# A change to a kernel

A Trainium2 kernel in raw Bass. Each change is traced through the code before it is run; then its result is given, and at the end why.

## The inputs

From the reference program:

~~~python
kernel_name = 'mk_decoder_postln_d1_seqx_r4_5ae26f'
~~~

The reference program's inputs, by name, type and shape:

~~~text
x: float32 [16, 112, 256]
ctx_768: float32 [16, 375, 192]
L0_attn_Wq: float32 [256, 256]
L0_attn_Wk: float32 [256, 64]
L0_attn_Wv: float32 [256, 64]
L0_attn_Wo: float32 [256, 256]
L0_xattn_Wq: float32 [256, 1024]
L0_xattn_Wk: float32 [192, 1024]
L0_xattn_Wv: float32 [192, 1024]
L0_xattn_Wout: float32 [1024, 256]
L0_xattn_bout: float32 [256]
L0_ffn_W1: float32 [1024, 256]
L0_ffn_b1: float32 [1024]
L0_ffn_W2: float32 [256, 1024]
L0_ffn_b2: float32 [256]
~~~

## The kernel

This version passes the check below. Parts that the changes do not touch are left out, as marked.

~~~python
from contextlib import ExitStack
import concourse.bass as bass
from concourse import mybir
F32 = mybir.dt.float32
F16 = mybir.dt.float16
ALU = mybir.AluOpType
ACT = mybir.ActivationFunctionType
AX = mybir.AxisListType
P = 128
NB, T, D = 16, 112, 256
NT = NB * T
NH_S, NG, DH_S = 16, 4, 16
NJ = NH_S // NG
DPAD = 32
SC, CD = 375, 192
NKEY = NB * SC
NH, DH = 8, 128
INNER = NH * DH
FF = 4 * D
LN_EPS = 1e-5
WSCALE = 32.0
KT = 125
NKT = NKEY // KT
GT = 4
NGRP = NKT // GT
QB = 256
NQB = NT // QB
QT = QB // P
KC = 500
NKC = NKEY // KC
QC = 448
NQC = NT // QC
VW = 2 * DH + 1
KPAD = 16
SIM_SCALE = 1.5 * DH ** -0.5
LIFT = 5.545177444479562 / SIM_SCALE
WA_Q, WA_K, WA_V = 0, NJ * P, NJ * P + P
WA_N = WA_V + NG * DH_S
CH = 1000
def build(nc, xT, x, WA, Wo, ctxT, Wq, Wk, Wv, Wout, bout, W1T, b1, W2T, b2, o_dram, out):
    with ExitStack() as top:
# ... lines 42 to 45 left out
        def credit(eng, s, n):
            eng.sem_inc(s, n)
        psum = top.enter_context(nc.psum_tensor("psum", [P, 8, 512], F32))
# ... lines 49 to 59 left out
        def counted(eng, start, end, step):
            return eng.Fori(start, end - step + 1, step)
        def chain(eng, s):
            n = [0]
            def run(ins):
                n[0] += 1
                ins.then_inc(s, 1)
                eng.wait_ge(s, n[0])
            return run
        def layer_norm(tag, to_dram=False):
            s_agg, s_sq, s_r = sem(tag + "agg"), sem(tag + "sqrt"), sem(tag + "rstd")
            s_n, s_t, s_hi, s_lo, s_cp = [sem(tag + n) for n in ("norm", "tr", "hi", "lo", "copy")]
            s_st = [sem(f"{tag}store{r}") for r in range(2)]
            with nc.Block() as block:
                @block.vector
                def _(v):
# ... lines 76 to 83 left out
                    def low(b, r):
                        v.wait_ge(s_hi, b + r + 1)
                        v.tensor_tensor(yT_lo[:, :, bass.ds((b + r) * T, T)],
                                        psum[:, r, 0:2 * T].rearrange("p (k t) -> p k t", k=2),
                                        yT_hi[:, :, bass.ds((b + r) * T, T)],
                                        ALU.subtract).then_inc(s_lo, 1)
                    def normalise(b):
                        for r in range(2):
# ... lines 92 to 96 left out
                            v.tensor_scalar(norm_buf[r][:, :], res[:, b + r, :], meanvar[:, b + r, 0:1],
                                            rstd[:, bass.ds(b + r, 1)], ALU.subtract, ALU.mult).then_inc(s_n, 1)
# ... lines 99 to 110 left out
                def _(a):
                    a.wait_ge(s_agg, NB + 1)
                    a.activation(rstd[:, :], rstd[:, :], ACT.Sqrt).then_inc(s_sq, 1)
                    if not to_dram:
                        with counted(a, 0, NB, 2) as b:
                            for r in range(2):
                                a.wait_ge(s_t, b + r + 3)
                                a.activation(yT_hi[:, :, bass.ds((b + r) * T, T)],
                                             psum[:, r, 0:2 * T].rearrange("p (k t) -> p k t", k=2),
                                             ACT.Copy).then_inc(s_hi, 1)
# ... lines 121 to 143 left out
                def _(sp):
# ... lines 145 to 148 left out
                    with counted(sp, 0, NB, 2) as b:
                        for r in range(2):
                            sp.wait_ge(s_n, b + r + 1)
                            sp.dma_start(out[bass.ds((b + r) * T, T), :], norm_buf[r][:, :]).then_inc(
# ... lines 153 to 155 left out
        with ExitStack() as ab:
# ... lines 157 to 161 left out
            wkv = {n: [sb(ab, f"w{n}_{part}", [P, INNER], F16) for part in ("hi", "lo", "s_hi", "s_lo")]
                   for n in "kv"}
            with ExitStack() as pa:
# ... lines 165 to 173 left out
                q_hi = sb(pa, "q_hi", [P, NJ, NT], F16)
                q_lo = sb(pa, "q_lo", [P, NJ, NT], F16)
# ... lines 176 to 194 left out
                tasks = [[(lambda st: st[:, :, 0:INNER], Wq.rearrange("(k p) n -> p k n", p=P))],
# ... lines 196 to 199 left out
                with nc.Block() as block:
                    @block.sync
                    def _(sp):
# ... lines 203 to 206 left out
                        for i, task in enumerate(tasks):
                            if i >= 2:
                                sp.wait_ge(s_staged, i - 1)
                            for dst, src in task:
                                sp.dma_start(dst(stage[i % 2]), src).then_inc(s_stage[i % 2], 16)
                    @block.gpsimd
                    def _(g):
# ... lines 214 to 223 left out
                        for i, task in enumerate(tasks):
# ... lines 225 to 234 left out
                            elif i in (1, 2):
                                hi, lo, s_hi, s_lo = wkv["kv"[i - 1]]
# ... lines 237 to 241 left out
                            elif i == 3:
                                hi, lo = [w[:, :, :].rearrange("p h n -> p (h n)") for w in (wout_hi, wout_lo)]
                                run(g.tensor_copy(hi, flat))
                                run(g.tensor_tensor(lo, flat, hi, ALU.subtract))
                            else:
                                c0 = (i - 4) * CH
                                hi, lo, s = [t[:, c0:c0 + CH] for t in (ctx_hi, ctx_lo, ctx_s)]
# ... lines 249 to 255 left out
                    def _(pe):
                        pe.wait_ge(s_split, 4)
                        with pe.Fori(0, NQC) as c:
                            cols = bass.ds(c * QC, QC)
# ... lines 260 to 297 left out
                        def weighted_v(b, r):
# ... lines 299 to 305 left out
                            mm.then_inc(s_av, 1)
# ... lines 307 to 341 left out
                    def _(a):
                        with a.Fori(0, NQC) as c:
                            cols = bass.ds(c * QC, QC)
                            for j in range(NJ):
                                a.wait_ge(s_pj, c * 6 + j + 1)
                                a.activation(q_hi[:, j, cols], psum[:, j, 0:QC], ACT.Copy,
                                             scale=1 / WSCALE).then_inc(s_ph, 1)
                            a.wait_ge(s_pj, c * 6 + NJ + 1)
                            a.wait_ge(s_prep, 2)
                            for g in range(NG):
                                rows32 = slice(g * DPAD, (g + 1) * DPAD)
                                a.activation(kb_hi[rows32, g, cols], psum[rows32, NJ, 0:QC], ACT.Copy,
                                             scale=1 / WSCALE).then_inc(s_ph, 1)
                        def exps(b, r):
                            u = b * 2 + r
                            a.wait_ge(s_sub, u + 3)
                            a.wait_ge(s_T, u + 1)
                            a.activation(prob[r][:, :, :], shifted[r][:, :, :], ACT.Exp,
                                         scale=DH_S ** -0.5).then_inc(s_exp, 1)
                        def copy_probT(b, r):
                            u = b * 2 + r
                            a.wait_ge(s_T, u + 3)
                            a.wait_ge(s_av, u + 1)
                            a.activation(probT[r][:, :, :].rearrange("p (c h) t -> p c (h t)", c=2),
                                         psum[0:T, 4:6, 0:4 * T], ACT.Copy).then_inc(s_ptc, 1)
                        def copy_attT(b):
                            a.wait_ge(s_at, b + 2)
                            a.activation(attT[:, :, :], psum[:, 7, 0:2 * T].rearrange("p (k t) -> p k t", k=2),
                                         ACT.Copy).then_inc(s_atc, 1)
# ... lines 371 to 387 left out
                    def _(v):
# ... lines 389 to 394 left out
                        v.tensor_scalar(wa_hi[:, :, :], wa32[:, :, :], WSCALE, None, ALU.mult).then_inc(s_split, 1)
                        v.wait_ge(s_split, 2)
                        v.tensor_tensor(yT_lo[:, :, :], x32[:, :, :], yT_hi[:, :, :],
                                        ALU.subtract).then_inc(s_split, 1)
                        v.scalar_tensor_tensor(wa_lo[:, :, :], wa32[:, :, :], WSCALE, wa_hi[:, :, :],
                                               ALU.mult, ALU.subtract).then_inc(s_split, 1)
                        credit(v, s_pl, 9)
                        v.wait_ge(s_prep, 3)
                        with v.Fori(0, NQC) as c:
                            cols = bass.ds(c * QC, QC)
                            for j in range(NJ):
                                v.wait_ge(s_ph, c * 8 + j + 1)
                                v.scalar_tensor_tensor(q_lo[:, j, cols], psum[:, j, 0:QC], 1 / WSCALE,
                                                       q_hi[:, j, cols], ALU.mult, ALU.subtract).then_inc(s_pl, 1)
                            for g in range(NG):
                                rows32 = slice(g * DPAD, (g + 1) * DPAD)
                                v.wait_ge(s_ph, c * 8 + NJ + g + 1)
                                v.scalar_tensor_tensor(kb_lo[rows32, g, cols], psum[rows32, NJ, 0:QC], 1 / WSCALE,
                                                       kb_hi[rows32, g, cols], ALU.mult,
                                                       ALU.subtract).then_inc(s_pl, 1)
                            v.wait_ge(s_pj, c * 6 + 6)
                            v.tensor_scalar(vs[:, bass.ds(c * 4, 4), :, 0:DH_S],
                                            psum[0:T, 5, 0:256].rearrange("p (b g d) -> p b g d", b=4, g=NG),
                                            1 / WSCALE, None, ALU.mult).then_inc(s_pl, 1)
                        def shift(b, r):
# ... lines 420 to 426 left out
                            for c in range(2):
                                ins = v.tensor_tensor(
                                    shifted[r][:, 4 * c:4 * c + 4, :],
                                    psum[0:T, 2 * r + c, 0:4 * T].rearrange("p (h t) -> p h t", h=4),
                                    mx[r][:, 4 * c:4 * c + 4].unsqueeze(2).broadcast_to([T, 4, T]), ALU.subtract)
                            ins.then_inc(s_sub, 1)
                        def normalise(b, r):
                            u = b * 2 + r
                            av = psum[0:T, 6, 0:8 * (DH_S + 1)].rearrange("p (h w) -> p h w", h=8)
                            v.wait_ge(s_av, u + 3)
# ... lines 437 to 439 left out
                            heads = att[:, :].rearrange("p (g j d) -> p j g d", g=NG, j=NJ)
                            for jj in range(2):
                                ins = v.tensor_tensor(
                                    heads[:, 2 * r + jj, :, :], av[:, 4 * jj:4 * jj + 4, 0:DH_S],
                                    rden[:, 4 * jj:4 * jj + 4].unsqueeze(2).broadcast_to([T, 4, DH_S]), ALU.mult)
                            ins.then_inc(s_nrm, 1)
# ... lines 446 to 464 left out
                        batch(0, first=True)
                        with v.Fori(1, NB - 1) as b:
                            batch(b)
                        batch(NB - 1, last=True)
                        residual(NB - 1)
            layer_norm("ln1_")
            with ExitStack() as pb:
                k_hi = sb(pb, "k_hi", [P, 2, NKEY + KPAD], F16)
                k_lo = sb(pb, "k_lo", [P, 2, NKEY + KPAD], F16)
                v_all = sb(pb, "v_all", [P, NKT, VW], F16)
                q_hi = sb(pb, "qx_hi", [P, 2, QB], F16)
                q_lo = sb(pb, "qx_lo", [P, 2, QB], F16)
                shifted = [sb(pb, f"sx{r}", [P, GT, QB], F32) for r in range(2)]
                e32 = [sb(pb, f"e32_{r}", [P, GT, QB], F32) for r in range(2)]
                e_hi = [sb(pb, f"e_hi{r}", [P, GT, QB], F16) for r in range(2)]
                e_lo = [sb(pb, f"e_lo{r}", [P, GT, QB], F16) for r in range(2)]
                part_max = sb(pb, "part_max", [P, QT, NKC], F32)
                row_max = sb(pb, "row_max", [P, QT], F32)
                diag = sb(pb, "diag", [P, QB], F32)
                max_b = sb(pb, "max_b", [P, QB], F32)
                o_buf = sb(pb, "o_buf", [P, QT, VW], F32)
                (s_init, s_part, s_qk, s_sub, s_e, s_hi, s_lo, s_av, s_oev, s_od, s_rm, s_dg) = [
                    sem("b_" + n) for n in ("init", "part", "qk", "sub", "e", "hi", "lo", "av", "oev",
                                            "od", "rm", "dg")]
                s_full = [sem(f"b_full{i}") for i in range(2)]
                s_free = [sem(f"b_free{i}") for i in range(2)]
                HG = NQB * NGRP
                LAST_QB = NQB - 1
                START, START_PARTS = (26, 24), 1 + NKC + NGRP
                MID, MID_PARTS = (15, 13), 3
                ENDING, ENDING_PARTS = (20, 18), 1 + NGRP
                MID7 = (14, 12)
                HEAD = [LAST_QB * MID[i] + ENDING[i] for i in range(2)]
                HEAD_PARTS = LAST_QB * MID_PARTS + ENDING_PARTS
                class Turns:
                    def __init__(self, banks=(0, 0), parts=0):
                        self.banks, self.parts = list(banks), parts
                        self.more, self.more_parts = [0, 0], 0
                    def bank(self, i):
                        self.more[i] += 1
                        return self.banks[i] + self.more[i]
# ... lines 506 to 511 stand in the diff
                def block_turns(h, qb, kind):
                    mid, parts = (MID, MID_PARTS) if kind in ("k", "v") else (MID7, 1)
# ... lines 514 to 547 stand in the diff
                            block_steps(h, qb, "k")
                        block_steps(h, LAST_QB, "v")
                    with eng.Fori(0, LAST_QB) as qb:
                        block_steps(NH - 1, qb, "m")
                    block_steps(NH - 1, LAST_QB, "")
                def start_tasks(eng, side):
                    t = Turns()
                    side(t, ("q", 0, 0), 0, 0, 0, 0)
                    with counted(eng, 0, NKC, 2) as c:
                        loop = Turns([1 + c // 2, c // 2], 1 + c)
                        for r in range(2):
                            side(loop, ("k", 1 - r, r), 0, 0, c, 0)
                    with counted(eng, 0, NGRP, 2) as c:
                        loop = Turns([7 + c // 2 * 3, 6 + c // 2 * 3], 1 + NKC + c)
                        for r in range(2):
                            for task in (("m", 0, c + r), ("m", 1, c + r), ("v", r, c + r)):
                                side(loop, task, 0, 0, 0, 0)
                    t = Turns([START[0] - 1, START[1]], START_PARTS)
                    side(t, ("b", 0, 0), 0, 0, 0, 0)
                with nc.Block() as block:
                    @block.tensor
                    def _(pe):
                        def scores(f, step, hp, np_, r):
                            pe.wait_ge(s_sub, f + 1)
                            for i in range(GT):
                                keys = bass.ds((step * GT + i) * KT, P)
                                for n, (k, q) in enumerate(((k_hi, q_hi), (k_hi, q_lo), (k_lo, q_hi))):
                                    mm = pe.matmul(psum[:, 2 * r + i // 2, (i % 2) * QB:(i % 2 + 1) * QB],
                                                   lhsT=k[:, hp, keys], rhs=q[:, np_, :],
                                                   start=(n == 0), stop=(n == 2))
                            mm.then_inc(s_qk, 1)
                        def attend(f, step, r, first=False, last=False):
                            pe.wait_ge(s_lo, f + 3)
                            for i in range(GT):
                                for t in range(QT):
                                    start, stop = first and i == 0, last and i == GT - 1
                                    hi, lo = (e_hi, VW), (e_lo, DH + 1)
                                    for n, (e, w) in enumerate((lo, hi) if stop else (hi, lo)):
                                        mm = pe.matmul(psum[:, 4 + t, 0:w], lhsT=e[r][0:KT, i, t * P:(t + 1) * P],
                                                       rhs=v_all[0:KT, step * GT + i, 0:w],
                                                       start=start and n == 0, stop=stop and n == 1)
                            mm.then_inc(s_av, 1)
                        def side(turns, task, h, n, k0, q0):
                            what, i, index = task
                            pe.wait_ge(s_free[i], turns.bank(i))
                            hd = bass.ds(h * DH, DH)
                            bank = psum[:, 6 + i, :]
                            if what == "q":
                                for x, (k, w, y) in enumerate([(k, w, y) for k in range(2) for w, y in (
                                        (wq_hi, yT_hi), (wq_hi, yT_lo), (wq_lo, yT_hi))]):
                                    mm = pe.matmul(bank[:, 0:QB], lhsT=w[:, k, hd], rhs=y[:, k, bass.ds(q0, QB)],
                                                   start=(x == 0), stop=(x == 5))
                            elif what == "k":
                                whi, wlo, wshi, wslo = wkv["k"]
                                for x, (w, y) in enumerate(((whi, ctx_hi), (whi, ctx_lo), (wlo, ctx_hi),
                                                            (wshi, ctx_s), (wslo, ctx_s))):
                                    mm = pe.matmul(bank[:, 0:KC], lhsT=w[:, hd],
                                                   rhs=y[:, bass.ds((k0 + index) * KC, KC)],
                                                   start=(x == 0), stop=(x == 4))
                            elif what == "v":
                                whi, wlo, wshi, wslo = wkv["v"]
                                for g in range(GT):
                                    keys = bass.ds((index * GT + g) * KT, P)
                                    for x, (y, w) in enumerate(((ctx_hi, whi), (ctx_hi, wlo), (ctx_lo, whi),
                                                                (ctx_s, wshi), (ctx_s, wslo))):
                                        mm = pe.matmul(bank[:, g * DH:(g + 1) * DH], lhsT=y[:, keys],
                                                       rhs=w[:, hd], start=(x == 0), stop=(x == 4))
                            elif what == "m":
                                mm = pe.matmul(bank[:, 0:KC], lhsT=q_hi[:, n & 1, i * P:(i + 1) * P],
                                               rhs=k_hi[:, h & 1, bass.ds(index * KC, KC)], start=True, stop=True)
                            else:
                                pe.wait_ge(s_dg, n + 1)
                                mm = pe.matmul(bank[:, 0:QB], lhsT=ones[:, :], rhs=diag[:, :],
                                               start=True, stop=True)
                            mm.then_inc(s_full[i], 1)
                        def block_steps(h, qb, kind):
                            n = h * NQB + qb
                            f0 = n * NGRP
                            turns = block_turns(h, qb, kind)
                            h1, q1 = (h + 1, 0) if kind == "v" else (h, qb * QB + QB)
                            def sides(tasks):
                                for task in tasks:
                                    side(turns, task, h + 1 if task[0] == "k" else h1, n + 1, qb * 2, q1)
                            def step(s, r, before, between, after):
                                sides(before)
                                if isinstance(s, int) and s >= NGRP - 2:
                                    if kind:
                                        scores(f0 + s + 2, s + 2 - NGRP, h1 & 1, (n + 1) & 1, r)
                                else:
                                    scores(f0 + s + 2, s + 2, h & 1, n & 1, r)
                                sides(between)
                                first = isinstance(s, int) and s == 0
                                if first:
                                    pe.wait_ge(s_oev, n + 1)
                                attend(f0 + s, s, r, first, isinstance(s, int) and s == NGRP - 1)
                                sides(after)
                            walk(pe, turns, kind, step)
                        credit(pe, s_av, 2)
                        pe.wait_ge(s_init, 4)
                        start_tasks(pe, side)
                        for i in range(2):
                            pe.wait_ge(s_free[i], START[i] + (1 if i else 0))
                        scores(0, 0, 0, 0, 0)
                        scores(1, 1, 0, 0, 1)
                        heads(pe, block_steps)
                    @block.scalar
                    def _(a):
                        def exps(f, r):
                            a.wait_ge(s_sub, f + 3)
                            a.wait_ge(s_lo, f + 1)
                            a.activation(e32[r][0:KT, :, :], shifted[r][0:KT, :, :], ACT.Exp,
                                         scale=SIM_SCALE).then_inc(s_e, 1)
# ... lines 660 to 704 stand in the diff
                            v.wait_ge(s_qk, f + 1)
                            v.wait_ge(s_hi, f + 1)
                            for c in range(2):
                                ins = v.tensor_tensor(
                                    shifted[r][0:KT, 2 * c:2 * c + 2, :],
# ... lines 710 to 733 stand in the diff
                                ins = v.tensor_reduce(part_max[:, i, one], bank[:, 0:KC], AX.X, ALU.max)
                            else:
                                v.wait_ge(s_free[0], number)
                                v.wait_ge(s_free[1], turns.banks[1] + turns.more[1] + 1)
                                v.tensor_reduce(row_max[:, :], part_max[:, :, :], AX.X, ALU.max).then_inc(s_rm, 1)
                                v.wait_ge(s_rm, n + 1)
                                v.tensor_tensor(diag[:, :].rearrange("p (t q) -> p t q", t=QT),
                                                ident[:, :].unsqueeze(1).broadcast_to([P, QT, P]),
                                                row_max[:, :].unsqueeze(2).broadcast_to([P, QT, P]),
                                                ALU.mult).then_inc(s_dg, 1)
                                v.wait_ge(s_full[i], number)
                                ins = v.tensor_scalar(max_b[:, :], bank[:, 0:QB], -LIFT, None, ALU.add)
                            ins.then_inc(s_free[i], 1)
                            if what == "b":
                                v.wait_ge(s_free[i], number + 1)
                        def block_steps(h, qb, kind):
                            n = h * NQB + qb
                            f0 = n * NGRP
                            turns = block_turns(h, qb, kind)
                            h1 = h + 1 if kind == "v" else h
                            def sides(tasks):
                                for task in tasks:
                                    side(turns, task, h + 1 if task[0] == "k" else h1, n + 1, qb * 2, 0)
                            def step(s, r, before, between, after):
                                sides(before)
                                spread = [t for t in between if t[0] == "b"]
                                sides(spread)
                                if kind or not (isinstance(s, int) and s >= NGRP - 2):
                                    shift(f0 + s + 2, r)
                                sides([t for t in between if t[0] != "b"])
                                sides(after)
                            walk(v, turns, kind, step)
                        credit(v, s_sub, 2)
                        for i in range(2):
                            credit(v, s_free[i], 1)
                        for t in (k_hi, k_lo):
                            v.memset(t[:, :, NKEY:NKEY + KPAD], 0.0).then_inc(s_init, 1)
                        v.memset(v_all[:, :, DH:DH + 1], 1.0).then_inc(s_init, 1)
                        v.memset(part_max[:, :, :], 0.0).then_inc(s_init, 1)
                        v.wait_ge(s_init, 4)
                        start_tasks(v, side)
                        shift(0, 0)
                        shift(1, 1)
                        heads(v, block_steps)
                    @block.gpsimd
                    def _(g):
                        credit(g, s_lo, 2)
                        with counted(g, 0, NH * HG, 2) as f:
                            for r in range(2):
                                g.wait_ge(s_hi, f + (r + 3))
                                g.tensor_tensor(e_lo[r][0:KT, :, :], e32[r][0:KT, :, :], e_hi[r][0:KT, :, :],
                                                ALU.subtract).then_inc(s_lo, 1)
                    @block.sync
                    def _(sp):
                        credit(sp, s_od, 16)
                        with sp.Fori(0, NH) as h:
                            with sp.Fori(0, NQB) as qb:
                                sp.wait_ge(s_oev, h * NQB + qb + 2)
                                sp.dma_start(o_dram[bass.ds(qb * QB, QB), bass.ds(h * VW, VW)].rearrange(
                                    "(t p) w -> p t w", p=P), o_buf[:, :, :]).then_inc(s_od, 16)
                        sp.wait_ge(s_od, NH * NQB * 16 + 16)
        with ExitStack() as cd:
# ... lines 796 to 800 left out
            with ExitStack() as pc:
                w32 = [sb(pc, f"w32_{i}", [P, 2 * FF], F32) for i in range(2)]
                below = [sb(pc, f"below{i}", [P, 2 * FF], F32) for i in range(2)]
                scale, above_of, below_of = [sb(pc, n, [P, 2], F32) for n in ("scale", "above_of", "below_of")]
                sum_p = sb(pc, "sum_p", [P, 2], F32)
                raw = [sb(pc, f"raw{r}", [T, NH, VW], F32) for r in range(2)]
                o_sum = [sb(pc, f"o_sum{r}", [T, NH, DH], F32) for r in range(2)]
                rden = [sb(pc, f"rden_c{r}", [T, NH], F32) for r in range(2)]
                oT_hi = [sb(pc, f"oT_hi{r}", [P, NH, T], F16) for r in range(2)]
                oT_lo = [sb(pc, f"oT_lo{r}", [P, NH, T], F16) for r in range(2)]
                s_w, s_bias, s_b1, s_b2 = sem("c_w"), sem("c_bias"), sem("c_b1"), sem("c_b2")
                s_raw = [sem(f"c_raw{r}") for r in range(2)]
                (s_below, s_ab, s_tot, s_t, s_seed, s_rd, s_sum, s_on, s_tr, s_hi, s_lo, s_wp, s_add, s_bn) = [
                    sem("c_" + n) for n in ("below", "ab", "tot", "t", "seed", "rd", "sum", "on", "tr", "hi", "lo",
                                            "wp", "add", "bn")]
                with nc.Block() as block:
                    @block.sync
                    def _(sp):
                        def load_raw(b):
                            for r in range(2):
                                sp.wait_ge(s_on, b + (r + 1))
                                sp.dma_start(raw[r][:, :, :].rearrange("p h w -> p (h w)"),
                                             o_dram[bass.ds((b + r) * T, T), :]).then_inc(s_raw[r], 16)
# ... lines 824 to 831 left out
                        with counted(sp, 2, NB, 2) as b:
# ... lines 833 to 836 left out
                    def _(g):
                        def add_parts(b):
                            for r in range(2):
                                g.wait_ge(s_raw[r], b * 8 + 16)
                                g.wait_ge(s_tr, b + (r + 1))
                                g.tensor_tensor(o_sum[r][:, :, :], raw[r][:, :, 0:DH], raw[r][:, :, DH + 1:VW],
# ... lines 843 to 845 left out
                        with g.Fori(0, NB) as b:
                            g.tensor_tensor(res[:, b, :], res[:, b, :], bout_b[:, :], ALU.add).then_inc(s_seed, 1)
                        with counted(g, 2, NB, 2) as b:
# ... lines 849 to 854 left out
                    def _(v):
# ... lines 856 to 860 left out
                        def thresholds():
                            v.wait_ge(s_tot, 1)
                            v.tensor_scalar(scale[:, :], psum[:, 7, 0:2], 1.0 / (D * FF), 1e-8,
                                            ALU.mult, ALU.max).then_inc(s_t, 1)
                            v.wait_ge(s_t, 1)
                            v.tensor_scalar(above_of[:, :], scale[:, :], 0.5, None, ALU.mult).then_inc(s_t, 1)
                            v.tensor_scalar(below_of[:, :], scale[:, :], -0.5, None, ALU.mult).then_inc(s_t, 1)
                        def ternary():
                            for i in range(2):
                                v.wait_ge(s_below, i + 1)
                                wt = (w1t, w2t)[i][:, :, :].rearrange("p k n -> p (k n)")
                                v.scalar_tensor_tensor(wt, w32[i][:, :], above_of[:, i:i + 1], below[i][:, :],
                                                       ALU.is_gt, ALU.subtract).then_inc(s_ab, 1)
                        def normalise(b, r):
                            v.wait_ge(s_raw[r], b * 8 + 16)
                            v.reciprocal(rden[r][:, :], raw[r][:, :, DH]).then_inc(s_rd, 1)
                            v.wait_ge(s_rd, b + (r + 1))
                            v.wait_ge(s_sum, b + (r + 1))
                            v.tensor_tensor(o_sum[r][:, :, :], o_sum[r][:, :, :],
                                            rden[r][:, :].unsqueeze(2).broadcast_to([T, NH, DH]),
                                            ALU.mult).then_inc(s_on, 1)
                        def low(b, r):
                            v.wait_ge(s_hi, b + (r + 1))
                            v.tensor_tensor(oT_lo[r][:, :, :].rearrange("p (c h) t -> p c (h t)", c=2),
                                            psum[:, 2 * r:2 * r + 2, 0:4 * T],
                                            oT_hi[r][:, :, :].rearrange("p (c h) t -> p c (h t)", c=2),
                                            ALU.subtract).then_inc(s_lo, 1)
                        def residual(b, r):
                            v.wait_ge(s_wp, b + (r + 3))
                            v.scalar_tensor_tensor(res[:, b + r, :], psum[0:T, 4 + r, 0:D], 1 / WSCALE,
                                                   res[:, b + r, :], ALU.mult, ALU.add).then_inc(s_add, 1)
# ... lines 892 to 914 left out
                    def _(a):
                        with counted(a, 0, NB, 2) as b:
                            for r in range(2):
                                a.wait_ge(s_tr, b + (r + 3))
                                a.wait_ge(s_wp, b + (r + 1))
                                a.activation(oT_hi[r][:, :, :].rearrange("p (c h) t -> p c (h t)", c=2),
                                             psum[:, 2 * r:2 * r + 2, 0:4 * T], ACT.Copy).then_inc(s_hi, 1)
# ... lines 922 to 951 left out
            with ExitStack() as pd:
# ... lines 953 to 958 left out
                with nc.Block() as block:
                    @block.tensor
                    def _(pe):
                        credit(pe, s_f2, NI)
                        with pe.Fori(0, NQC) as c:
                            cols = bass.ds(c * QC, QC)
# ... lines 965 to 987 left out
                    def _(v):
# ... lines 989 to 991 left out
                        with v.Fori(0, NQC) as c:
                            v.wait_ge(s_f2, c * NI + NI)
                            for f in range(NF):
# ... lines 995 to 997 left out
                                v.tensor_tensor(hT_lo[:, f, :], h32[f % 2][:, :], hT_hi[:, f, :],
                                                ALU.subtract).then_inc(s_hl, 1)
# ... lines 1000 to 1038 left out
~~~

## The check

Each version is built for the chip and then run in the instruction-level simulator with its race detector on. The run must end, and the outputs must be finite and agree with the reference within bounds. A version can fail by a data race, a semaphore race, a deadlock, NaN or inf, wrong values, a read of memory that it has not written, or a refusal by the build. The simulator fills memory that was never written with NaN and refuses most reads of bytes that still belong to an earlier tile.

## Change 1, to the kernel above

~~~diff
--- before.py
+++ after.py
@@ -506,6 +506,10 @@
                     def part(self):
                         self.more_parts += 1
                         return self.parts + self.more_parts
+                    def save(self):
+                        return self.banks, self.parts, list(self.more), self.more_parts
+                    def restore(self, saved):
+                        self.banks, self.parts, self.more, self.more_parts = saved
                     def skip(self, banks, parts):
                         self.banks = [self.banks[i] + banks[i] for i in range(2)]
                         self.parts = self.parts + parts
@@ -514,34 +518,42 @@
                     return Turns([START[i] + h * HEAD[i] + qb * mid[i] for i in range(2)],
                                  START_PARTS + h * HEAD_PARTS + qb * parts)
                 def walk(eng, turns, kind, step):
-                    if not kind:
-                        early = [[], [], [], []]
+                    def m(bank, piece):
+                        return [("m", bank, piece)]
+                    def v(bank, tile_group):
+                        return [("v", bank, tile_group)] if kind == "v" else []
+                    q, spread = [("q", 0, 0)], [("b", 0, 0)]
+                    if kind == "v":
+                        early = [(q, [], v(1, 0)), (m(0, 0), m(1, 0), v(0, 1)),
+                                 (m(1, 1), m(0, 1), v(1, 2)), (m(0, 2), m(1, 2), v(0, 3))]
+                    elif kind == "k":
+                        early = [(q, [("k", 1, 0)], []), ([("k", 0, 1)], m(1, 0), m(0, 0)),
+                                 (m(1, 1), m(0, 1), []), (m(1, 2), m(0, 2), [])]
                     else:
-                        early = [[("k", 1, 0)] if kind == "k" else [],
-                                 ([("k", 0, 1)] if kind == "k" else []) + [("m", 0, 0), ("m", 1, 0)],
-                                 [("m", 0, 1), ("m", 1, 1)], [("m", 0, 2), ("m", 1, 2)]]
+                        early = [(q, [], []), ([], m(0, 0), m(1, 0)),
+                                 (m(0, 1), m(1, 1), []), (m(0, 2), m(1, 2), [])]
                     for s in range(4):
-                        tasks = early[s] + ([("v", s % 2, s)] if kind == "v" else [])
-                        only_v = tasks[:1] == [("v", s % 2, s)]
-                        step(s, s % 2, [("q", 0, 0)] if s == 0 and kind else [],
-                             [] if only_v else tasks[:1], tasks if only_v else tasks[1:])
-                    pairs = 3
-                    with eng.Fori(0, pairs) as j:
-                        done = (turns.banks, turns.parts, list(turns.more), turns.more_parts)
-                        per = [0, 0] if not kind else [4, 4] if kind == "v" else [3, 3]
-                        per_parts = 2 if kind == "v" else 0
-                        turns.skip([j * per[0], j * per[1]], j * per_parts)
-                        for r in range(2):
-                            s, p = j * 2 + (4 + r), j * 3 + 3
-                            tasks = [("m", 0, p), ("m", 1, p), ("m", 0, p + 1)] if r == 0 else \
-                                [("m", 1, p + 1), ("m", 0, p + 2), ("m", 1, p + 2)]
-                            v = [("v", r, s)] if kind == "v" else []
-                            step(s, r, [], tasks[:1] if kind else [], (tasks[1:] if kind else []) + v)
-                        turns.banks, turns.parts, turns.more, turns.more_parts = done
-                        turns.skip([pairs * n for n in per], pairs * per_parts)
-                    for s in (10, 11):
-                        step(s, s % 2, [], [("b", 0, 0)] if s == 10 and kind else [],
-                             [("v", s % 2, s)] if kind == "v" else [])
+                        step(s, s % 2, *(early[s] if kind else ([], [], [])))
+                    trips = 3
+                    per = [0, 0] if not kind else [4, 4] if kind == "v" else [3, 3]
+                    per_parts = 2 if kind == "v" else 0
+                    with eng.Fori(0, trips) as j:
+                        saved = turns.save()
+                        turns.skip([j * n for n in per], j * per_parts)
+                        s, p = j * 2 + 4, j * 3 + 3
+                        if kind == "v":
+                            step(s, 0, m(1, p), m(0, p), m(1, p + 1) + v(0, s))
+                            step(s + 1, 1, m(1, p + 2), m(0, p + 1), v(1, s + 1) + m(0, p + 2))
+                        elif kind:
+                            step(s, 0, m(1, p), m(0, p), m(1, p + 1))
+                            step(s + 1, 1, m(0, p + 1), m(1, p + 2), m(0, p + 2))
+                        else:
+                            step(s, 0, [], [], [])
+                            step(s + 1, 1, [], [], [])
+                        turns.restore(saved)
+                    turns.skip([trips * n for n in per], trips * per_parts)
+                    step(10, 0, [], spread if kind else [], v(1, 10))
+                    step(11, 1, [], [], v(0, 11))
                 def heads(eng, block_steps):
                     with eng.Fori(0, NH - 1) as h:
                         with eng.Fori(0, LAST_QB) as qb:
@@ -660,45 +672,20 @@
                             a.wait_ge(s_av, f + 1)
                             a.activation(e_hi[r][0:KT, :, :], shifted[r][0:KT, :, :], ACT.Exp,
                                          scale=SIM_SCALE).then_inc(s_hi, 1)
-                        def side(turns, task, h, n, k0, q0):
-                            what, i, index = task
-                            number = turns.bank(i)
-                            if what not in "qkv":
-                                return
-                            if what == "q":
-                                dst, src = q_hi[:, n & 1, :], psum[:, 6 + i, 0:QB]
-                            elif what == "k":
-                                dst = k_hi[:, h & 1, bass.ds((k0 + index) * KC, KC)]
-                                src = psum[:, 6 + i, 0:KC]
-                            else:
-                                dst = v_all[0:KT, bass.ds(index * GT, GT), 0:DH]
-                                src = psum[0:KT, 6 + i, :].rearrange("p (g d) -> p g d", g=GT)
-                            a.wait_ge(s_full[i], number)
-                            a.activation(dst, src, ACT.Copy, scale=1 / WSCALE).then_inc(s_part, 1)
-                        def block_steps(h, qb, kind):
-                            n = h * NQB + qb
-                            f0 = n * NGRP
-                            turns = block_turns(h, qb, kind)
-                            h1 = h + 1 if kind == "v" else h
-                            def sides(tasks):
-                                for task in tasks:
-                                    side(turns, task, h + 1 if task[0] == "k" else h1, n + 1, qb * 2, 0)
-                            def step(s, r, before, between, after):
-                                sides(before)
-                                if kind or not (isinstance(s, int) and s >= NGRP - 2):
-                                    exps(f0 + s + 2, r)
-                                sides(between)
-                                sides(after)
-                            walk(a, turns, kind, step)
-                            a.wait_ge(s_av, f0 + NGRP + 2)
+                        def block_steps(n, groups):
+                            with counted(a, 2, groups, 2) as s:
+                                for r in range(2):
+                                    exps(n * NGRP + s + r, r)
+                            a.wait_ge(s_av, n * NGRP + NGRP + 2)
                             a.wait_ge(s_od, n * 16 + 16)
                             a.activation(o_buf[:, :, :], psum[:, 4:6, 0:VW], ACT.Copy).then_inc(s_oev, 1)
                         credit(a, s_hi, 2)
                         credit(a, s_oev, 1)
-                        start_tasks(a, side)
                         exps(0, 0)
                         exps(1, 1)
-                        heads(a, block_steps)
+                        with a.Fori(0, NH * NQB - 1) as n:
+                            block_steps(n, NGRP + 2)
+                        block_steps(NH * NQB - 1, NGRP)
                     @block.vector
                     def _(v):
                         def shift(f, r):
@@ -710,24 +697,25 @@
                                     psum[0:KT, 2 * r + c, :].rearrange("p (i q) -> p i q", i=2),
                                     max_b[0:KT, :].unsqueeze(1).broadcast_to([KT, 2, QB]), ALU.subtract)
                             ins.then_inc(s_sub, 1)
-                        def low(dst, src, hi):
-                            return v.scalar_tensor_tensor(dst, src, 1 / WSCALE, hi, ALU.mult, ALU.subtract)
+                        def split(turns, dst_hi, dst_lo, src):
+                            v.tensor_scalar(dst_hi, src, 1 / WSCALE, None, ALU.mult).then_inc(s_part, 1)
+                            v.wait_ge(s_part, turns.part())
+                            return v.scalar_tensor_tensor(dst_lo, src, 1 / WSCALE, dst_hi, ALU.mult, ALU.subtract)
                         def side(turns, task, h, n, k0, q0):
                             what, i, index = task
                             number = turns.bank(i)
                             bank = psum[:, 6 + i, :]
                             if what in "qkv":
-                                v.wait_ge(s_part, turns.part())
+                                v.wait_ge(s_full[i], number)
                             if what == "q":
-                                ins = low(q_lo[:, n & 1, :], bank[:, 0:QB], q_hi[:, n & 1, :])
+                                ins = split(turns, q_hi[:, n & 1, :], q_lo[:, n & 1, :], bank[:, 0:QB])
                             elif what == "k":
                                 cols = bass.ds((k0 + index) * KC, KC)
-                                ins = low(k_lo[:, h & 1, cols], bank[:, 0:KC], k_hi[:, h & 1, cols])
+                                ins = split(turns, k_hi[:, h & 1, cols], k_lo[:, h & 1, cols], bank[:, 0:KC])
                             elif what == "v":
                                 tiles4 = bass.ds(index * GT, GT)
-                                ins = low(v_all[0:KT, tiles4, DH + 1:VW],
-                                          psum[0:KT, 6 + i, :].rearrange("p (g d) -> p g d", g=GT),
-                                          v_all[0:KT, tiles4, 0:DH])
+                                ins = split(turns, v_all[0:KT, tiles4, 0:DH], v_all[0:KT, tiles4, DH + 1:VW],
+                                            psum[0:KT, 6 + i, :].rearrange("p (g d) -> p g d", g=GT))
                             elif what == "m":
                                 v.wait_ge(s_full[i], number)
                                 one = slice(index, index + 1) if isinstance(index, int) else bass.ds(index, 1)
~~~

### Trace

1. The hunks in order.
 - `Turns` gains `save` and `restore`, touching `banks`, `parts`, `more` and `more_parts`.
 - `walk` is rewritten. It changes which side task (`q`,`k`,`v`,`m`,`b`) sits before, between or after in each step, and the bank (PSUM 6 or 7) of most `v` tasks.
 - ScalarE loses `side`, its `start_tasks` call and its `walk`. It keeps the `exps` calls and the `o_buf` copy, in plain loops over `n`.
 - VectorE gains `split`, which writes `q_hi`, `k_hi` and the hi part of `v_all`, increments `s_part`, waits for it, then writes the lo part. Its `side` now waits on `s_full[i]` for q/k/v.

2. Sizes: NKEY = 6000, NKC = 12, NKT = 48, NGRP = 12, NT = 1792, NQB = 7, LAST_QB = 6, NH*NQB = 56.

3. Do the bank counts still meet `MID`, `ENDING` and `MID7`?
 - Kind "v", bank 0: q, m0, v1, m1, m2, v3 make 6. The loop adds 3 × (m,v,m,m) = 12, then b and v11. Total 20.
 - Kind "v", bank 1: v0, m0, m1, v2, m2 make 5, plus 12, plus v10. Total 18. `ENDING` is (20, 18).
 - Kind "k", bank 0: q, k, m0, m1, m2 = 5, plus 9, plus b = 15. Bank 1: k and three m = 4, plus 9 = 13. `MID` is (15, 13).
 - Kind "m" drops the two k tasks: 14 and 12, equal to `MID7`.
 The `per` values [4,4] and [3,3] match each trip.

4. Does `restore` leave stale counts? `save` copies `self.more`, and `skip` rebinds `banks` rather than changing it in place. In the body `banks` is base + j·per and `more` grows. After `turns.restore(saved)` both are back, and `turns.skip([trips * n ...])` adds 12 or 9. For "v" trip j = 1, bank 0 numbers are base+4+3+1..4, continuing the pre-loop 3 (q, m0, v1) only if `more[0]` before the loop is 3. Correction: it is 6 before the loop by step 3, so trip 0 covers 7..10, trip 1 covers 11..14, trip 2 covers 15..18, b is 19 and v11 is 20. Contiguous.

5. Are all pieces of the maximum covered? Early gives 0, 1, 2 on each bank. p = 3, 6, 9 gives p, p+1, p+2 on each bank, in kinds "v", "k" and "m". So all 12 columns of `part_max[:, i, :]` are refreshed before b at step 10. There VectorE waits `s_free[1]` for `banks[1] + more[1] + 1`. In kind "v" that is base + 17 + 1, which is 17 finished tasks plus the credit; v10 comes later, in `after`. The count fits.

6. `s_part`: who increments now? Only `v.tensor_scalar(dst_hi, ...).then_inc(s_part, 1)`, followed by `v.wait_ge(s_part, turns.part())`. Start: q gives 1, k gives 1+c+r+1 up to 13, v gives 13+1..13+12 = 25 = START_PARTS. A "k" block takes 3 (q,k,k). A "v" block takes 1+4+6+2 = 13 and `per_parts` is 2. An "m" block takes 1. These match `HEAD_PARTS` = 31. No ScalarE increment remains, so no wait can be met by another engine's. The wait between hi and lo matters, because the Trainium skill's Vector page says back-to-back VectorE operations do not make a read-after-write safe; it is present.

7. Operand legality of `split`: fp32 PSUM in, fp16 SBUF out, fp32 immediate, `None` as second scalar. `scalar_tensor_tensor` then has one PSUM input and one SBUF input, within the one-PSUM-tensor limit. The v form is `[125, 4, 128]` on both sides. All operands start at partition 0. The value is the same scaled copy, rounded to fp16.

8. PSUM 6/7: PE writes, and only VectorE reads now. PE waits `s_free[i] >= number`, meaning number−1 tasks finished plus the credit of 1. VectorE waits `s_full[i] >= number`, and `s_free` is incremented by the second instruction of `split`, after the first has been waited for. One bank therefore never sees both engines.

9. Does a v task overwrite `v_all` while `attend` still reads it? Group s is read by `attend(f0 + s, ...)` in step s. Every v sits in `after`: v(1,0) step 0, v(0,1), v(1,2) and v(0,3) steps 1 to 3, v(0,s) and v(1,s+1) in the loop, v(1,10), v(0,11). The v matmul follows `attend` on PE, matmuls complete in program order, and VectorE writes only after `s_full`. Closed.

10. Are the new `v_all` bytes visible to the next head? v(0,11) is followed on bank 0 by q, whose PE wait on `s_free[0]` comes first in the next block. v(1,10) is on bank 1. With kind "k" the next bank-1 task is k(1,0) in step 0. With kind "m" it is m(1,0), last in step 1, long before `attend` of step 10. Group 0, from v(1,0), was already covered inside the "v" block by m(1,0).

11. Does a reader of `q_hi` wait for q? m(1,0) is on bank 1 while q is on bank 0. Kind "k" does k(0,1) before m(1,0), so PE has waited `s_free[0]` past q. Kind "v" does m(0,0) first, and so does kind "m". Next-block scores at steps 10 and 11 come later. `q_hi[(n+1) & 1]` was last read by block n−1's scores, issued by its step 9, before the q matmul. `k_hi[(h+1) & 1]` was last read by head h−1, also earlier on PE.

12. Can PE and VectorE block each other? PE order is before, scores, between, attend, after. VectorE order is before, b, shift, rest of between, after.
 - Loop trip, step s: PE `before` m(1,p) needs the earlier bank-1 task, which VectorE handles in an earlier step. Scores F needs shift F−2.
 - VectorE handles `before`, then shift F needs scores F and `exps(F-2)`, which needs attend F−4, two PE steps back.
 - `between` on PE needs only tasks VectorE reaches before or without it. `attend(F-2)` needs shift F−2, already passed.
 - Step 10: PE issues scores f0+12 (needs shift f0+10, VectorE step 8), then b waits `s_dg`, which VectorE gives before its shift.
 Per-bank order is equal on both engines in every step. No cycle.

13. ScalarE loops: `counted(a, 2, 14, 2)` is Fori(2, 13, 2), so s = 2..12 and `exps` 12n+2 .. 12n+13. The next n starts at 12n+14. The last call, groups = 12, gives s = 2..10 and ends at 671 = 12·56−1. Parity: r equals f & 1. `s_av` is waited at 12n+14, the credit 2 plus 12(n+1). `s_od` at 16n+16 and `s_oev` keep one per block. `exps(12n+13)` needs attend 12n+11, not 12n+12, while PE's next first attend needs `s_oev` n+2, so no cycle appears.

14. Removed waits: ScalarE's `s_full` waits went with its PSUM reads, and VectorE now holds them. The printed lines show no remaining use of the old `low` in this block. Pads of `k_hi` and the ones column are still set by memsets counted in `s_init`, disjoint from what `split` writes.

15. Weighing: counts, coverage, visibility and progress all close. The riskiest new access is VectorE's hi write into `v_all` under the moved v banks. It is closed by `v.wait_ge(s_full[i], number)` with v always placed after `attend`, and for the later reader by PE's `pe.wait_ge(s_free[i], turns.bank(i))`. The forecast is a pass.

Verdict before the run: it passes the check (chance of passing: 90 in 100).

### Result

The version passed the check.

## Why change 1 passed

A near version failed with a data race:

~~~text
RaceCondition: Single-core race (core 0)
READ(qx_hi) without proper synchronization with prior op WRITE(qx_hi) which is DVE instruction #3336, but this READ is only synchronized with DVE instructions through #3335.
Prior Instruction I-5366 : DVE TensorScalarPtr out=[dt.float16@qx_hi_set:R[DVE_tmp_5364][[512, 128], [1, 256]]] in=[dt.float32@psum_set+3072:[[4096, 128], [1, 256]], 0.03125] op0=AluOpType.mult reverse0=False op1=AluOpType.bypass reverse1=False apply_transpose=False is_tensor_scalar_addr=False is_scalar_tensor_tensor=False is_tensor_tensor_scan=False negate_second_output=False  update:S[b_part]++1
[cut]
~~~

From that version to this one:

~~~diff
--- before.py
+++ after.py
@@ -527,8 +527,10 @@
                         early = [(q, [], v(1, 0)), (m(0, 0), m(1, 0), v(0, 1)),
                                  (m(1, 1), m(0, 1), v(1, 2)), (m(0, 2), m(1, 2), v(0, 3))]
+                    elif kind == "k":
+                        early = [(q, [("k", 1, 0)], []), ([("k", 0, 1)], m(1, 0), m(0, 0)),
+                                 (m(1, 1), m(0, 1), []), (m(1, 2), m(0, 2), [])]
                     else:
-                        k = [[("k", i, 1 - i)] if kind == "k" else [] for i in range(2)]
-                        early = [(q, k[1], []), (k[0], m(1, 0), m(0, 0)),
-                                 (m(1, 1), m(0, 1), []), (m(1, 2), m(0, 2), [])]
+                        early = [(q, [], []), ([], m(0, 0), m(1, 0)),
+                                 (m(0, 1), m(1, 1), []), (m(0, 2), m(1, 2), [])]
                     for s in range(4):
                         step(s, s % 2, *(early[s] if kind else ([], [], [])))
~~~

The weak point is the first `m` matmul after a `q` task. It reads `q_hi` (`qx_hi` in the message), which VectorE now writes through `split`. PE has no wait of its own on that write; only the bank wait `pe.wait_ge(s_free[i], turns.bank(i))` orders it, and `q` uses bank 0. So, with the bank waits alone, some bank-0 task must precede the early `m(1, 0)` in the kind that is neither "k" nor "v", which has no other bank-1 task between `q` and it.

In the kind that is neither "k" nor "v", the line `early = [(q, [], []), ([], m(0, 0), m(1, 0)),` puts `m(0, 0)` first. Its wait is met only once the `q` split has finished, and PE then goes on to `m(1, 0)`. Kind "k" has `("k", 0, 1)` first, and kind "v" has `m(0, 0)` first.

The near version used `(k[0], m(1, 0), m(0, 0))` for both non-"v" kinds. With `k[0]` empty, `m(1, 0)` came straight after `q` and waited only on `s_free[1]`. The message names the `qx_hi` write, the `op0=AluOpType.mult` by 0.03125 that increments `b_part`, as one instruction beyond what the reader had waited for. The printed part does not name the reader. The two versions differ only in the early `m` tasks of the kind that is neither "k" nor "v", and there only `m(1, 0)` reads `q_hi` before a later bank-0 task, so the reader is that matmul.

The earlier passing kernel had `("m", 0, 0), ("m", 1, 0)` in that order. The rule, that a read by another engine needs a wait covering its producer when no barrier stands between, comes from the message and from the code's semaphores.

The trace in hindsight. The forecast was right. Step 11 decided it: "Kind "v" does m(0,0) first, and so does kind "m"", with k(0,1) serving kind "k". Step 4 wrote "base+4+3+1..4" for trip 1, and corrected it in place: with 6 tasks before the loop the numbers are base+11 to base+14. Step 1 overstates one thing: it says that most `v` tasks change bank, but in a "v" block six of the twelve do (groups 0 to 3, 10 and 11), while the six of the loop keep theirs. Nothing later rests on it. The recounts (20, 18), (15, 13), (14, 12), 25, 13, 31 and 671 hold. Step 15 placed the greatest risk in `v_all`, while the near version broke at `q_hi`, the access that step 11 had closed. The pass settles the doubts about `s_part` counts and about progress in the simulator; on a chip this is not run.

To carry over. When tasks are reordered across two banks whose free semaphores also carry the ordering of a shared SBUF buffer, check for each kind of block that a task on the writer's bank comes before the first reader on the other bank, including kinds where an optional task is empty.
